# A change to a kernel

A Trainium2 kernel in raw Bass. Each change is traced through the code before it is run; then its result is given, and at the end why.

## The inputs

The reference program's inputs, by name, type and shape:

~~~text
x: float32 [16, 512, 128]
adj: float32 [16, 512, 512]
L0_gnn_W_q: float32 [128, 128]
L0_gnn_W_k: float32 [128, 128]
L0_gnn_W_v: float32 [128, 128]
L0_gnn_W_e: float32 [8, 1]
L0_gnn_W_o: float32 [128, 128]
L1_gnn_fc_w: float32 [128, 1024]
L1_gnn_fc_b: float32 [1024]
L1_gnn_q_w: float32 [128, 1]
L1_gnn_q_b: float32 [1]
L1_gnn_k_w: float32 [128, 1]
L1_gnn_k_b: float32 [1]
L1_gnn_fp_w: float32 [1024, 128]
L1_gnn_fp_b: float32 [128]
~~~

## The kernel

This version passes the check below. Parts that the changes do not touch are left out, as marked.

~~~python
import concourse.bass as bass
from concourse import mybir
from contextlib import ExitStack
def gnn_kernel(nc, x, adj, W_q, W_k, W_v, W_e, W_o, fc_w, fc_b, q_w, q_b, k_w, k_b, fp_w, fp_b, out):
    fp32 = mybir.dt.float32
    bf16 = mybir.dt.bfloat16
    i32 = mybir.dt.int32
    ALU = mybir.AluOpType
    ACT = mybir.ActivationFunctionType
    AX_X = mybir.AxisListType.X
    B, N, D = x.shape
    H = W_e.shape[0]
    HD = D // H
    P = 128
    NT = N // P
    HG = P // 32
    G = H // HG
    NEG = -1000000000.0
# ... lines 19 to 22 left out
    with ctx:
        def sb(name, shape, dt=fp32):
            return ctx.enter_context(nc.sbuf_tensor(name, shape, dt))
        def sem(name):
            return ctx.enter_context(nc.semaphore(name))
        HALF = 2 * H
        PARTS = ((0, 0), (0, 1), (1, 0), (1, 1), (0, 2), (2, 0))
        KR = HD * len(PARTS)
# ... lines 31 to 37 stand in the diff
        wkT = sb("wkT", [P, P])
        wvT = sb("wvT", [P, P])
# ... lines 40 to 47 left out
        wf = sb("wf", [P, D])
        bf = sb("bf", [P, D])
        qw = sb("qw", [P, D])
        kw = sb("kw", [P, D])
        qkcol = sb("qkcol", [P, 2])
        qkb = sb("qkb", [P, 2])
# ... lines 54 to 61 stand in the diff
        nrm = sb("nrm", [P, 2 * H])
        nab = sb("nab", [P, 2 * H])
# ... lines 64 to 66 left out
        X = sb("X", [P, NT, D])
        XR = sb("XR", [P, NT, D])
        A = [sb(f"A{i}", [P, NT, N]) for i in range(2)]
        AT = [sb(f"AT{i}", [P, 2, NT, N]) for i in range(2)]
# ... lines 71 to 74 left out
        V = [sb(f"V{i}", [P, NT, H, 32]) for i in range(2)]
        TE = [sb(f"TE{i}", [P, 2, N]) for i in range(4)]
        XT = sb("XT", [P, N])
        MX = [sb(f"MX{i}", [P, NT, 8]) for i in range(2)]
        OH = sb("OH", [P, NT, N], bf16)
        PT = [sb(f"PT{i}", [P, NT, N], bf16) for i in range(2)]
        OS = sb("OS", [P, G, N])
        RD = [sb(f"RD{i}", [P, G, NT, HG]) for i in range(2)]
        ON = sb("ON", [P, NT, H, HD])
        ONT = sb("ONT", [P, N])
        Y = sb("Y", [P, NT, D])
        ST = sb("ST", [P, NT, 6])
        MV = sb("MV", [P, 2, NT, 2])
# ... lines 88 to 90 left out
        X1 = sb("X1", [P, NT, D])
        CS = sb("CS", [P, 3, NT, D], bf16)
        CR = sb("CR", [P, NT, D])
        XB = sb("XB", [P, NT, D])
        XH = sb("XH", [P, NT, D])
        GT = sb("GT", [P, N])
        Z = sb("Z", [P, NT, D])
# ... lines 98 to 105 stand in the diff
        prod = AT[1][:, 1, 0:2, :].rearrange("p t n -> p (t n)").rearrange("p (h d) -> p h d", h=H)
        gx = X
        gadj = A[0]
# ... lines 109 to 141 left out
        bank = [ctx.enter_context(nc.psum_tensor(f"bank{i}", [P, 512], fp32)) for i in range(8)]
        S_BANK, O_BANK, M_BANK = bank[0:4], bank[4:6], bank[6:8]
        s_w = sem("s_w")
        s_c = sem("s_c")
# ... lines 146 to 153 left out
        s_bad = sem("s_bad")
        s_cnt_ps = sem("s_cnt_ps")
        s_cnt = sem("s_cnt")
        s_ord_ps = sem("s_ord_ps")
        s_flags = sem("s_flags")
# ... lines 159 to 163 left out
        out_st = sem("out_st")
        p_full = sem("p_full")
        p_act = sem("p_act")
        p_dve = sem("p_dve")
# ... lines 168 to 175 left out
        m_act = sem("m_act")
        recip = sem("recip")
# ... lines 178 to 183 stand in the diff
        t_mv = sem("t_mv")
        t_rs = sem("t_rs")
        t_x1 = sem("t_x1")
# ... lines 187 to 193 stand in the diff
        g_proj_ps = sem("g_proj_ps")
        g_proj = sem("g_proj")
# ... lines 196 to 227 left out
        def general_sync(sp):
            with sp.Fori(0, B) as b:
                needed, k = turn(sp, b)
                f = k + 1
                with sp.If(needed > 0):
                    sp.dma_start(gx[:], x[bass.ds(b, 1)].rearrange("o (t p) d -> p (o t) d", p=P)).then_inc(g_in, 16)
                    sp.dma_start(gadj[:], adj[bass.ds(b, 1)].rearrange("o (t p) n -> p (o t) n", p=P)).then_inc(g_in, 16)
                    sp.wait_ge(g_y, f)
                    sp.dma_start(out[bass.ds(b, 1)].rearrange("o (t p) d -> p (o t) d", p=P), gy[:]).then_inc(g_out, 16)
        def general_scalar(act):
            with act.Fori(0, B) as b:
                needed, k = turn(act, b)
                f = k + 1
                with act.If(needed > 0):
                    for layer in (0, 1):
                        with act.Fori(0, NT) as it:
                            t = k * NT + it
                            for h in range(H):
                                r = t * H + h
                                act.wait_ge(g_max[layer], r + 1)
                                nc.scalar.activation(gp[:], gt2[:], ACT.Exp, bias=gmax[:, 0:1],
                                                     accum_out=gsum[:, 0:1]).then_inc(g_exp[layer], 1)
                            if layer:
                                act.wait_ge(g_z, t + 1)
                                nc.scalar.activation(gln[:], gz[:], ACT.Tanh, scale=0.5).then_inc(g_sig, 1)
# ... lines 253 to 265 left out
        def general_gpsimd(pool):
            with pool.Fori(0, B) as b:
                needed, k = turn(pool, b)
                f = k + 1
                with pool.If(needed > 0):
                    for layer in (0, 1):
                        pool.wait_ge(g_var[layer], f)
                        nc.gpsimd.tensor_tensor(grstd[:], gvar[:], mhalf[:, 0:NT], ALU.pow).then_inc(g_rstd[layer], 1)
        def general_vector(dve):
            flat = lambda m: m[:].rearrange("p t n -> p (t n)")
# ... lines 276 to 375 left out
        def general_tensor(pe):
            with pe.Fori(0, B) as b:
                needed, k = turn(pe, b)
                f = k + 1
                with pe.If(needed > 0):
# ... lines 381 to 391 left out
                    with pe.Fori(0, NT) as it:
# ... lines 393 to 411 left out
                        mm(bank[4][:, 0:D], goT[:], woT[:]).then_inc(g_y_ps[0], 1)
# ... lines 413 to 425 left out
                    for h in range(H):
# ... lines 427 to 429 left out
                        mm(bank[3][:], ones[:], gdiag[:].rearrange("p t n -> p (t n)")).then_inc(g_krow_ps, 1)
# ... lines 431 to 448 left out
        class Graph:
            def __init__(self, base, off=0, eng=None, products=None):
                self.base, self.off, self.eng = base, off, eng
                self.static = isinstance(base, int)
                self.products = {} if products is None else products
            def up(self, k):
                return Graph(self.base, self.off + k, self.eng, self.products)
            def at(self, per, i, unit=1):
                if self.static:
                    return ((self.base + self.off) * per + i + 1) * unit
                if per * unit not in self.products:
                    self.products[per * unit] = self.eng.snap(self.base * (per * unit))
                return self.products[per * unit] + (self.off * per + i + 1) * unit
            @property
# ... lines 463 to 504 stand in the diff
        def mbank(name):
# ... lines 506 to 512 stand in the diff
                    pe.wait_ge(stack_in, m.at(12, 11, 16))
                for e in range(2):
# ... lines 515 to 518 left out
                    mm(S_BANK[c][:], QK[par][0:KR, 1, h, jt * P:(jt + 1) * P], QK[par][0:KR, 0, h, :]).then_inc(qk_ready, 1)
            def values(m, quad, par):
# ... lines 521 to 527 stand in the diff
                                            tile_position=(0, 32 * c))
# ... lines 529 to 537 stand in the diff
                if s == HALF - 1 and nxt:
                    scores(nx, 0, 1 - p)
                if bef and s == 1:
# ... lines 541 to 553 stand in the diff
                if s == 4 and nxt:
                    shared("q")
                    pe.wait_ge(p_act, nx.at(8, 0))
                    mm(mbank("q")[:], wqT[:], XT[:]).then_inc(p_full, 1)
                    shared("k")
                    mm(mbank("k")[:], wkT[:], XT[:]).then_inc(p_full, 1)
                if s == 5 and shared("onT", bef):
                    pe.wait_ge(normed, pv.at(2, 1))
                    for t in range(NT):
                        last = nc.tensor.transpose(mbank("onT")[:, t * P:(t + 1) * P],
                                                   ON[:, t, :, :].rearrange("p h d -> p (h d)"), ident[:])
                    last.then_inc(t_full, 1)
                if s == 6 and shared("v", nxt):
                    for t in range(NT):
# ... lines 568 to 574 stand in the diff
                def adjT(j):
                    if shared(f"a{j}", nxt):
                        pe.wait_ge(a_in, nx.at(1, 0, 16))
# ... lines 578 to 596 left out
                if s == 11:
                    if shared("t2g0", main):
                        pe.wait_ge(m_act, n.at(3, 0))
                        for t in range(NT):
                            last = nc.tensor.transpose(mbank("t2g0")[:, t * P:(t + 1) * P], OS[:, 0, t * P:(t + 1) * P],
                                                       ident[:])
                        last.then_inc(m_full, 1)
# ... lines 604 to 632 stand in the diff
                if s == 2 and bef:
                    take(8, pv_done, 7, pv, OS[:, 1, :], O_BANK[1][:], t_act)
                if s == 2 and nxt:
                    take(8, p_full, 0, nx, XT[:], mbank("xT")[:], p_act)
                if s == 4 and nxt:
                    if not (n.static and n.base + n.off == -1):
                        act.wait_ge(spl_out, n.at(1, 0, 16))
                    take(8, p_full, 1, nx, SPL[:, 0, 0, :], mbank("q")[:], p_act)
                    take(8, p_full, 2, nx, SPL[:, 1, 0, :], mbank("k")[:], p_act)
                if s == 6 and bef:
                    take(5, t_full, 1, pv, ONT[:], mbank("onT")[:], t_act)
# ... lines 644 to 653 stand in the diff
                    if s == when and nxt:
                        take(8, p_full, 4 + j, nx, AT[1 - p][:, 0, j, :], mbank(f"a{j}")[:], p_act)
                for k, when in enumerate((10, 12)):
                    if s == when and main:
# ... lines 658 to 668 stand in the diff
                h = g * HG + c
                if s == 0 and e == 0:
# ... lines 671 to 677 left out
                flat = AT[p][:].rearrange("p a t n -> p (a t n)")
                nc.vector.scalar_tensor_tensor(TE[s % 4][:, e, :], flat[:, bass.ds(signs[h] + jt * N, N)],
                                               we[:, h:h + 1], S_BANK[c][:], ALU.mult, ALU.add).then_inc(biased, 1)
            def side(s, part):
                if main and s < NT and part == 0:
                    nc.vector.max(MX[p][:, s, :], A[p][:, s, :]).then_inc(maxed, 1)
                if main and s < NT and part == 1:
                    dve.wait_ge(maxed, n.at(4, s))
                    if s == 0 and not (n.static and n.base + n.off == 0):
                        dve.wait_ge(m_full, n.up(-1).at(3, 2))
                    nc.vector.tensor_scalar(OH[:, s, :], A[p][:, s, :], MX[p][:, s, 0:1], None, ALU.is_ge).then_inc(onehot, 1)
                def norm(g, m, full, ev, per, name, rd):
                    o = mbank(name)[:].rearrange("p (t h c) -> p t h c", t=NT, h=HG)
                    if part == 0:
                        dve.wait_ge(full, m.at(per, ev))
# ... lines 693 to 705 stand in the diff
                    dve.wait_ge(p_act, nx.at(8, 1 + part))
                    nc.vector.tensor_tensor(RES[:, part, :], mbank("qk"[part])[:], SPL[:, part, 0, :],
                                            ALU.subtract).then_inc(p_dve, 1)
                if bef and (s, part) == (8, 0):
                    dve.wait_ge(t_full, pv.at(5, 2))
# ... lines 711 to 740 stand in the diff
                for part in range(2):
# ... lines 742 to 753 stand in the diff
                    pool.wait_ge(p_dve, nx.at(6, a))
                    alone(n)
                    G_.tensor_scalar(SPL[:, a, 1, :], RES[:, a, :], 1.0, 0.0, ALU.mult, ALU.add)
                    pool.drain()
                    G_.tensor_tensor(SPL[:, a, 2, :], RES[:, a, :], SPL[:, a, 1, :], ALU.subtract).then_inc(p_pool, 1)
            def scale(layer, dst, src, done):
                pool.wait_ge(t_mv, pv.at(2, layer))
                alone(n)
                G_.tensor_scalar(VAR[:, layer, :], MV[:, layer, :, 1], 1.0, EPS, ALU.mult, ALU.add)
                G_.tensor_scalar(NM[:, layer, :], MV[:, layer, :, 0], -1.0, 0.0, ALU.mult, ALU.add)
                pool.drain()
                G_.tensor_tensor(RS[:, layer, :], VAR[:, layer, :], mhalf[:, 0:NT], ALU.pow)
                pool.drain()
                for t in range(NT):
                    last = G_.tensor_scalar(dst[:, t, :], src[:, t, :], NM[:, layer, t:t + 1], RS[:, layer, t:t + 1],
                                            ALU.add, ALU.mult)
                last.then_inc(done, 1)
            def masked(j):
                if nxt:
                    pool.wait_ge(p_dve, nx.at(6, 2 + j))
# ... lines 774 to 855 stand in the diff
                sp.dma_start(X[:], rows(x, nx)).then_inc(x_in, 16)
                if not first and not second:
# ... lines 858 to 865 stand in the diff
                sp.wait_ge(spl_out, parts_out)
                if not first and not second:
                    sp.wait_ge(qk_ready, scored)
                for r, parts in enumerate(PARTS):
                    for a in range(2):
                        sp.dma_start(QK[1 - p][HD * r:HD * r + HD, a, :, :],
                                     scratch[1 - p, :, a, parts[a], :].rearrange("(h d) i -> d h i", h=H)).then_inc(stack_in, 16)
        block = ctx.enter_context(nc.Block())
        @block.sync
        def _(sp):
            for dst, src in ((wq_rows, W_q), (wk_rows, W_k), (wv_rows, W_v), (wo_rows, W_o), (fcw[:], fc_w)):
                sp.dma_start(dst, src).then_inc(s_w, 16)
            sp.dma_start(we[:], W_e.rearrange("h o -> o h").to_broadcast([P, H])).then_inc(s_w, 16)
            sp.dma_start(fcb[:], fc_b.rearrange("(o n) -> o n", o=1)).then_inc(s_w, 16)
            sp.dma_start(fcb8[:], fc_b.rearrange("(h n) -> h n", h=H)).then_inc(s_w, 16)
            sp.dma_start(fpw[:], fp_w.rearrange("(h c) n -> c h n", h=H)).then_inc(s_w, 16)
            sp.dma_start(fpb[:], fp_b.rearrange("(o n) -> o n", o=1).to_broadcast([P, D])).then_inc(s_w, 16)
            sp.dma_start(qw[:], q_w.rearrange("n o -> o n").to_broadcast([P, D])).then_inc(s_w, 16)
            sp.dma_start(kw[:], k_w.rearrange("n o -> o n").to_broadcast([P, D])).then_inc(s_w, 16)
            sp.dma_start(qkcol[:, 0:1], q_w).then_inc(s_w, 16)
            sp.dma_start(qkcol[:, 1:2], k_w).then_inc(s_w, 16)
            sp.dma_start(qkb[:, 0:1], q_b.rearrange("(o n) -> o n", o=1).to_broadcast([P, 1])).then_inc(s_w, 16)
            sp.dma_start(qkb[:, 1:2], k_b.rearrange("(o n) -> o n", o=1).to_broadcast([P, 1])).then_inc(s_w, 16)
# ... lines 889 to 900 stand in the diff
            pool.affine_select(out=tri[:, 0:B], in_=tri[:, 0:B], compare_op=ALU.not_equal, fill=1.0, base=0,
# ... lines 902 to 907 stand in the diff
            for i in range(2):
                last = pool.memset(V[i][:], 1.0)
            last.then_inc(s_vones, 1)
            pool.wait_ge(s_norm, 1)
# ... lines 912 to 925 stand in the diff
            nc.vector.tensor_scalar(wqT[:], bank[0][:, 0:P], float(HD) ** -0.5, None, ALU.mult)
            nc.vector.tensor_copy(wkT[:], bank[0][:, P:2 * P])
# ... lines 928 to 951 left out
            nc.vector.tensor_copy(gst[:, 0:1], ones[:, 0:1]).then_inc(s_fold_in, 1)
# ... lines 953 to 957 left out
            nc.vector.tensor_copy(gst[:, 0:1], ones[:, 0:1]).then_inc(s_norm, 1)
# ... lines 959 to 979 left out
            nc.vector.tensor_scalar(weok[:], gst[:, 3:4], 1e-20, None, ALU.is_ge)
            nc.vector.tensor_copy(gst[:, 0:1], ones[:, 0:1]).then_inc(s_const, 1)
            dve.drain()
# ... lines 983 to 1001 stand in the diff
            for h in range(H):
                nc.tensor.transpose(bank[1 + h // 4][:, (h % 4) * P:(h % 4 + 1) * P], fcw[:, h * D:(h + 1) * D], ident[:])
            nc.tensor.transpose(bank[3][:, 0:H], fcb8[:], ident[0:H, 0:H]).then_inc(s_wT_ps, 1)
            pe.wait_ge(s_fold_in, 1)
            for h in range(H):
                mm(bank[4][:, 0:D], fcT[:, h, :], fpw[:, h, :], h == 0, h == H - 1)
            for h in range(H):
                mm(bank[5][:, 0:D], fcB[:, h, :], fpw[:, h, :], h == 0, h == H - 1)
# ... lines 1010 to 1021 stand in the diff
    import numpy as _np
# ... lines 1023 to 1035 left out
~~~

## The check

Each version is built for the chip and then run in the instruction-level simulator with its race detector on. The run must end, and the outputs must be finite and agree with the reference within bounds. A version can fail by a data race, a semaphore race, a deadlock, NaN or inf, wrong values, a read of memory that it has not written, or a refusal by the build. The simulator fills memory that was never written with NaN and refuses most reads of bytes that still belong to an earlier tile. The race detector takes semaphore waits and drains, with what follows from them, as order. Queue order serves between TensorE's matmuls and transposes, except in the row-tile case below; on another engine it does not order a compute instruction's write after an earlier compute instruction's read, whatever the distance. It also counts as data races, when nothing orders them, two engines on one PSUM bank and 32-partition quadrant, reads included; two matmuls from different row tiles of one tiling mode into one bank and quadrant; and two Pool instructions in which different Q7 cores both read or both write the same 16 partitions, the cores being counted from each operand's start partition. A wait on an engine's compute instruction covers its earlier compute instructions. Most reads of SBUF or PSUM bytes last written under another tensor's name are refused, padding included.

## Change 1, to the kernel above

~~~diff
--- before.py
+++ after.py
@@ -31,7 +31,7 @@
         ident = sb("ident", [P, P])
         identb = sb("identb", [P, P], bf16)
         ones = sb("ones", [P, P])
-        tri = sb("tri", [B, 2 * B])
+        tri = sb("tri", [B, 2 * B + 1])
         mhalf = sb("mhalf", [P, 2 * H])
         phalf = sb("phalf", [P, 2 * H])
         wqT = sb("wqT", [P, P])
@@ -54,8 +54,11 @@
         sgn = sb("sgn", [1, 2 * H], i32)
         gapmin = sb("gapmin", [P, 1])
         wesq = sb("wesq", [P, H])
+        fine = sb("fine", [P, B])
         checks = sb("checks", [P, B])
-        flags = sb("flags", [1, 2 * B], i32)
+        denoms = sb("denoms", [P, B, G * NT * HG])
+        tops = sb("tops", [P, B, NT, 2])
+        flags = sb("flags", [1, 2 * B + 1], i32)
         fcol = sb("fcol", [B, 1])
         weok = sb("weok", [P, 1])
         nsq = sb("nsq", [P, 4 * H])
@@ -98,8 +101,9 @@
         TH = sb("TH", [P, NT, D])
         U = sb("U", [P, NT, D])
         OUT = sb("OUT", [P, NT, D])
-        CK = sb("CK", [P, 4, 2 * NT])
-        CD = sb("CD", [P, 3, G * NT * HG])
+        CD = sb("CD", [P, 1])
+        CK = [A[0][:, t, 0:B * NT * 2].rearrange("p (b t k) -> p b t k", t=NT, k=2) for t in range(4)]
+        CR2 = A[1][:, 0, :].rearrange("p (b r) -> p b r", b=B)
         wq_rows, wk_rows, wv_rows, wo_rows = (A[1][:, 0, i * P:(i + 1) * P] for i in range(4))
         fcT = A[1][:, 1:3, :].rearrange("p t n -> p (t n)").rearrange("p (h d) -> p h d", h=H)
         fcB = AT[1][:, 0, 0:2, :].rearrange("p t n -> p (t n)").rearrange("p (h d) -> p h d", h=H)
@@ -178,6 +182,7 @@
         normed = sem("normed")
         t_full = sem("t_full")
         t_act = sem("t_act")
+        t_th = sem("t_th")
         t_y = sem("t_y")
         t_z = sem("t_z")
         t_u = sem("t_u")
@@ -187,7 +192,6 @@
         t_cs = sem("t_cs")
         t_xb = sem("t_xb")
         t_out = sem("t_out")
-        t_ck = sem("t_ck")
         g_in = sem("g_in")
         g_xT_ps = sem("g_xT_ps")
         g_xT = sem("g_xT")
@@ -463,42 +467,32 @@
             def index(self):
                 return bass.ds(self.base + self.off, 1)
         def bodies(eng, body):
-            body(Graph(0, -1), 1, True, False, False)
-            body(Graph(0), 0, True, True, False)
-            with eng.Fori(1, B - 2, 2) as n:
-                odd = Graph(n, 0, eng)
-                body(odd, 1, True, True, True)
-                body(odd.up(1), 0, True, True, True)
-            body(Graph(B - 1), 1, False, True, True)
-            body(Graph(B), 0, False, False, True)
+            def peeled(m):
+                body(Graph(m), m % 2, *(0 <= m + rel < B for rel in (1, 0, -1, -2)))
+            for m in (-1, 0, 1):
+                peeled(m)
+            with eng.Fori(2, B - 3, 2) as n:
+                even = Graph(n, 0, eng)
+                body(even, 0, True, True, True, True)
+                body(even.up(1), 1, True, True, True, True)
+            for m in range(B - 2, B + 2):
+                peeled(m)
         USES = (
-            ("xT", 0, p_act, 0, 8, 1), ("t2g1", 1, normed, 1, 2, -1), ("q", 0, p_dve, 0, 6, 1), ("k", 1, p_dve, 1, 6, 1),
-            ("onT", 0, t_act, 1, 4, -1), ("v", 1, p_act, 3, 8, 1), ("wo", 0, t_y, 0, 1, -1), ("a0", 1, p_act, 4, 8, 1),
-            ("a1", 0, p_act, 5, 8, 1), ("oh0", 1, m_act, 1, 3, 0), ("t2g0", 0, normed, 0, 2, 0), ("a2", 1, p_act, 6, 8, 1),
-            ("oh1", 0, m_act, 2, 3, 0), ("gather", 1, t_act, 2, 4, -1), ("a3", 0, p_act, 7, 8, 1), ("fold", 1, t_z, 0, 1, -1))
+            ("fold", 1, t_z, 0, 1, -2), ("xT", 0, p_act, 0, 8, 1), ("t2g1", 1, normed, 1, 2, -1), ("q", 0, p_dve, 0, 6, 1),
+            ("k", 1, p_dve, 1, 6, 1), ("onT", 0, t_act, 1, 3, -1), ("v", 1, p_act, 3, 8, 1), ("wo", 0, t_y, 0, 1, -1),
+            ("a0", 1, p_act, 4, 8, 1), ("a1", 0, p_act, 5, 8, 1), ("oh0", 1, m_act, 1, 3, 0), ("t2g0", 0, normed, 0, 2, 0),
+            ("a2", 1, p_act, 6, 8, 1), ("oh1", 0, m_act, 2, 3, 0), ("a3", 1, p_act, 7, 8, 1), ("gather", 0, t_act, 2, 3, -1))
         NAMES = [u[0] for u in USES]
-        def exists(rel, n, has_next, has_before, main):
-            return {1: has_next, 0: main, -1: has_before}[rel]
-        def bank_free(pe, name, n, has_next, main, has_before):
+        def bank_free(pe, name, n):
             i = NAMES.index(name)
-            flags_now = {1: has_next, 0: main, -1: has_before}
-            for back in range(i - 2, -1, -2):
-                _, _, s, ev, per, rel = USES[back]
-                if flags_now[rel]:
-                    pe.wait_ge(s, n.up(rel).at(per, ev))
-                    return
-            if n.static:
-                m = n.base + n.off - 1
-                flags_then = {1: -1 <= m < B - 1, 0: 0 <= m < B, -1: 1 <= m}
-                if m < -1:
-                    return
-            else:
-                flags_then = {1: True, 0: True, -1: False}
-            for back in range(len(USES) - 1 - ((len(USES) - 1 - i) % 2), -1, -2):
-                _, _, s, ev, per, rel = USES[back]
-                if flags_then[rel]:
-                    pe.wait_ge(s, n.up(rel - 1).at(per, ev))
-                    return
+            for turn_back in (0, 1):
+                first_back = i - 2 if turn_back == 0 else len(USES) - 1 - ((len(USES) - 1 - i) % 2)
+                for back in range(first_back, -1, -2):
+                    _, _, s, ev, per, rel = USES[back]
+                    m = n.up(rel - turn_back)
+                    if not m.static or 0 <= m.base + m.off < B:
+                        pe.wait_ge(s, m.at(per, ev))
+                        return
         def rows(src, m):
             src = src[m.index] if not m.static else src[m.base + m.off:m.base + m.off + 1]
             return src.rearrange("o (t p) d -> p (o t) d", p=P)
@@ -506,7 +500,7 @@
             return M_BANK[USES[NAMES.index(name)][1]]
         def mm(o, l, r, start=True, stop=True):
             return nc.tensor.matmul(o, l, r, start=start, stop=stop)
-        def fast_tensor(pe, n, p, nxt, main, bef):
+        def fast_tensor(pe, n, p, nxt, main, bef, bef2):
             def scores(m, s, par):
                 g, jt, hp = s // (2 * NT), (s // 2) % NT, s % 2
                 if s == 0:
@@ -521,7 +515,7 @@
                 g, jt = quad // NT, quad % NT
                 pe.wait_ge(exped, m.at(HALF, 2 * quad + 1))
                 if jt == 0 and not (m.static and m.base + m.off == 0):
-                    pe.wait_ge(*((m_act, m.up(-1).at(3, 0)) if g == 0 else (t_act, m.up(-1).at(4, 0))))
+                    pe.wait_ge(*((m_act, m.up(-1).at(3, 0)) if g == 0 else (t_act, m.up(-1).at(3, 0))))
                 for c in range(HG):
                     last = nc.tensor.matmul(O_BANK[g][32 * c:32 * c + 32, :], V[par][:, jt, g * HG + c, :],
                                             TE[(2 * quad + c // 2) % 4][:, c % 2, :], start=jt == 0, stop=jt == NT - 1,
@@ -529,9 +523,9 @@
                 last.then_inc(pv_done, 1)
             def shared(name, when=True):
                 if when:
-                    bank_free(pe, name, n, nxt, main, bef)
+                    bank_free(pe, name, n)
                 return when
-            nx, pv = n.up(1), n.up(-1)
+            nx, pv, pv2 = n.up(1), n.up(-1), n.up(-2)
             for s in range(HALF):
                 if main and s < HALF - 1:
                     scores(n, s + 1, p)
@@ -541,13 +535,18 @@
                     values(pv, 2 * NT - 1, 1 - p)
                 if main and s >= 3 and s % 2:
                     values(n, (s - 3) // 2, p)
+                if s == 1 and shared("fold", bef2):
+                    pe.wait_ge(t_act, pv2.at(3, 2))
+                    for t in range(NT):
+                        last = mm(mbank("fold")[:, t * P:(t + 1) * P], GT[:, t * P:(t + 1) * P], wf[:])
+                    last.then_inc(t_full, 1)
                 if s == 2 and shared("xT", nxt):
                     pe.wait_ge(x_in, nx.at(1, 0, 16))
                     for t in range(NT):
                         last = nc.tensor.transpose(mbank("xT")[:, t * P:(t + 1) * P], X[:, t, :], ident[:])
                     last.then_inc(p_full, 1)
                 if s == 3 and shared("t2g1", bef):
-                    pe.wait_ge(t_act, pv.at(4, 0))
+                    pe.wait_ge(t_act, pv.at(3, 0))
                     for t in range(NT):
                         last = nc.tensor.transpose(mbank("t2g1")[:, t * P:(t + 1) * P], OS[:, 1, t * P:(t + 1) * P], ident[:])
                     last.then_inc(t_full, 1)
@@ -568,7 +567,7 @@
                         last = mm(mbank("v")[:, t * P:(t + 1) * P], XT[:, t * P:(t + 1) * P], wvT[:])
                     last.then_inc(p_full, 1)
                 if s == 7 and shared("wo", bef):
-                    pe.wait_ge(t_act, pv.at(4, 1))
+                    pe.wait_ge(t_act, pv.at(3, 1))
                     for t in range(NT):
                         last = mm(mbank("wo")[:, t * P:(t + 1) * P], ONT[:, t * P:(t + 1) * P], woT[:])
                     last.then_inc(t_full, 1)
@@ -604,29 +603,30 @@
                     adjT(2)
                 if s == 12:
                     onehotT(1)
-                    if shared("gather", bef):
-                        pe.wait_ge(t_cs, pv.at(1, 0))
-                        pe.wait_ge(m_act, pv.at(3, 2))
-                        for k in range(3):
-                            for j in range(NT):
-                                last = mm(mbank("gather")[:], CS[:, k, j, :], PT[1 - p][:, j, :], k == 0 and j == 0,
-                                          k == 2 and j == NT - 1)
-                        last.then_inc(t_full, 1)
                 if s == 13:
                     adjT(3)
-                    if shared("fold", bef):
-                        pe.wait_ge(t_act, pv.at(4, 2))
-                        for t in range(NT):
-                            last = mm(mbank("fold")[:, t * P:(t + 1) * P], GT[:, t * P:(t + 1) * P], wf[:])
+                if s >= 13 and bef:
+                    k = s - 13
+                    if k == 0:
+                        shared("gather")
+                        pe.wait_ge(m_act, pv.at(3, 2))
+                    pe.wait_ge(t_cs, pv.at(3, k))
+                    for j in range(NT):
+                        last = mm(mbank("gather")[:], CS[:, k, j, :], PT[1 - p][:, j, :], k == 0 and j == 0,
+                                  k == 2 and j == NT - 1)
+                    if k == 2:
                         last.then_inc(t_full, 1)
-        def fast_scalar(act, n, p, nxt, main, bef):
-            nx, pv = n.up(1), n.up(-1)
+                if bef and not nxt and not main and s == 10:
+                    pe.wait_ge(s_bad, 1)
+                    mm(S_BANK[0][0:B, 0:1], checks[:], ones[:, 0:1]).then_inc(s_cnt_ps, 1)
+                    pe.wait_ge(s_cnt, 1)
+                    mm(S_BANK[1][0:1, 0:2 * B + 1], fcol[:], tri[:]).then_inc(s_ord_ps, 1)
+        def fast_scalar(act, n, p, nxt, main, bef, bef2):
+            nx, pv, pv2 = n.up(1), n.up(-1), n.up(-2)
             def take(per, sem_, ev, m, out_, in_, done):
                 act.wait_ge(sem_, m.at(per, ev))
                 nc.scalar.copy(out_, in_).then_inc(done, 1)
             for s in range(HALF):
-                if s == 13 and bef:
-                    take(5, t_full, 3, pv, GT[:], mbank("gather")[:], t_act)
                 if main:
                     act.wait_ge(biased, n.at(2 * HALF, 2 * s + 1))
                     nc.scalar.activation(TE[s % 4][:], TE[s % 4][:], ACT.Exp).then_inc(exped, 1)
@@ -644,10 +644,8 @@
                 if s == 7 and nxt:
                     act.wait_ge(p_full, nx.at(8, 3))
                     act.wait_ge(s_vones, 1)
-                    for t in range(NT):
-                        last = nc.scalar.copy(V[1 - p][:, t, :, 0:HD],
-                                              mbank("v")[:, t * P:(t + 1) * P].rearrange("p (h d) -> p h d", h=H))
-                    last.then_inc(p_act, 1)
+                    nc.scalar.copy(V[1 - p][:, :, :, 0:HD].rearrange("p t h d -> p (t h) d"),
+                                   mbank("v")[:].rearrange("p (h d) -> p h d", d=HD)).then_inc(p_act, 1)
                 if s == 10 and main:
                     take(8, pv_done, 3, n, OS[:, 0, :], O_BANK[0][:], m_act)
                 for j, when in enumerate((8, 9, 11, 13)):
@@ -658,11 +656,55 @@
                         act.wait_ge(m_full, n.at(3, 2 * k))
                         nc.scalar.copy(PT[p][:, 2 * k:2 * k + 2, :].rearrange("p t n -> p (t n)"),
                                        mbank(f"oh{k}")[:].bitcast(bf16)).then_inc(m_act, 1)
-                if s == 14 and bef:
-                    act.wait_ge(t_z, pv.at(1, 0))
-                    nc.scalar.activation(TH[:], Z[:], ACT.Tanh, scale=0.5).then_inc(t_act, 1)
-        def fast_vector(dve, n, p, nxt, main, bef):
-            nx, pv = n.up(1), n.up(-1)
+                if s == 3 and bef2:
+                    act.wait_ge(t_z, pv2.at(1, 0))
+                    nc.scalar.activation(TH[:], Z[:], ACT.Tanh, scale=0.5).then_inc(t_th, 1)
+                if s == 15 and bef:
+                    take(5, t_full, 3, pv, GT[:], mbank("gather")[:], t_act)
+        def which_need_general(dve):
+            m2, b2, l2, w2 = CK
+            dve.drain()
+            nc.vector.tensor_scalar(m2, tops[:], -1.0, 1.0, ALU.mult, ALU.add)
+            dve.drain()
+            nc.vector.tensor_scalar(b2, m2, NEG, None, ALU.mult)
+            dve.drain()
+            nc.vector.tensor_scalar(w2, b2, 0.0, None, ALU.max)
+            nc.vector.tensor_scalar(m2, b2, 0.0, None, ALU.min)
+            dve.drain()
+            nc.vector.tensor_scalar(l2, m2, 0.01, None, ALU.mult)
+            nc.vector.tensor_tensor(b2, w2, m2, ALU.subtract)
+            dve.drain()
+            nc.vector.tensor_tensor(l2, l2, w2, ALU.add)
+            nc.vector.tensor_tensor(b2[:, :, :, 0], b2[:, :, :, 0], b2[:, :, :, 1], ALU.add)
+            dve.drain()
+            nc.vector.tensor_tensor(l2[:, :, :, 0], l2[:, :, :, 0], l2[:, :, :, 1], ALU.subtract)
+            nc.vector.tensor_scalar(b2[:, :, :, 0], b2[:, :, :, 0], 2.0 ** -21, None, ALU.mult)
+            dve.drain()
+            nc.vector.tensor_scalar(b2[:, :, :, 0], b2[:, :, :, 0], gapmin[:, 0:1], None, ALU.add)
+            dve.drain()
+            nc.vector.tensor_tensor(w2[:, :, :, 0], l2[:, :, :, 0], b2[:, :, :, 0], ALU.is_ge)
+            nc.vector.tensor_scalar(CR2, denoms[:], 1e20, None, ALU.is_le)
+            dve.drain()
+            nc.vector.scalar_tensor_tensor(CR2, denoms[:], 1e-30, CR2, ALU.is_ge, ALU.mult)
+            nc.vector.tensor_reduce(checks[:], w2[:, :, :, 0], AX_X, ALU.min)
+            dve.drain()
+            nc.vector.tensor_reduce(fine[:], CR2, AX_X, ALU.min)
+            nc.vector.tensor_scalar(checks[:], checks[:], weok[:, 0:1], None, ALU.mult)
+            dve.drain()
+            nc.vector.tensor_tensor(checks[:], checks[:], fine[:], ALU.mult)
+            dve.drain()
+            nc.vector.tensor_scalar(checks[:], checks[:], -1.0, 1.0, ALU.mult, ALU.add).then_inc(s_bad, 1)
+            dve.wait_ge(s_cnt_ps, 1)
+            nc.vector.tensor_scalar(fcol[:], S_BANK[0][0:B, 0:1], 0.5, None, ALU.is_ge).then_inc(s_cnt, 1)
+            dve.wait_ge(s_ord_ps, 1)
+            nc.vector.tensor_copy(flags[:], S_BANK[1][0:1, 0:2 * B + 1]).then_inc(s_flags, 1)
+        def where_needed(eng, general):
+            eng.wait_ge(s_flags, 1)
+            how_many = eng.value_load(flags[0:1, 2 * B:2 * B + 1], min_val=0, max_val=B)
+            with eng.If(how_many > 0):
+                general(eng)
+        def fast_vector(dve, n, p, nxt, main, bef, bef2):
+            nx, pv, pv2 = n.up(1), n.up(-1), n.up(-2)
             def bias(s, e):
                 g, jt, hp = s // (2 * NT), (s // 2) % NT, s % 2
                 c = 2 * hp + e
@@ -693,13 +735,17 @@
                         nc.vector.reciprocal(rd[:, g, :, :], o[:, :, :, HD]).then_inc(recip, 1)
                     else:
                         dve.wait_ge(recip, m.at(2, g))
-                        for t in range(NT):
-                            last = nc.vector.tensor_tensor(
-                                ON[:, t, g * HG:(g + 1) * HG, :], o[:, t, :, 0:HD],
-                                rd[:, g, t, :].rearrange("p (h o) -> p h o", o=1).to_broadcast([P, HG, HD]), ALU.mult)
-                        last.then_inc(normed, 1)
+                        nc.vector.tensor_tensor(
+                            ON[:, :, g * HG:(g + 1) * HG, :], o[:, :, :, 0:HD],
+                            rd[:, g, :, :].rearrange("p t (h o) -> p t h o", o=1).to_broadcast([P, NT, HG, HD]),
+                            ALU.mult).then_inc(normed, 1)
                 if s == 4 and bef:
                     norm(1, pv, t_full, 0, 5, "t2g1", RD[1 - p])
+                if (s, part) == (5, 0) and bef:
+                    nc.vector.tensor_copy(denoms[:, pv.index, :].rearrange("p o r -> p (o r)"),
+                                          RD[1 - p][:].rearrange("p g t h -> p (g t h)"))
+                if (s, part) == (4, 0) and main:
+                    nc.vector.tensor_copy(tops[:, n.index, :, :].rearrange("p o t k -> p (o t) k"), MX[p][:, :, 0:2])
                 if s == 12 and main:
                     norm(0, n, m_full, 1, 3, "t2g0", RD[p])
                 if s == 5 and nxt:
@@ -711,30 +757,29 @@
                     dve.wait_ge(xr_in, pv.at(1, 0, 16))
                     nc.vector.tensor_tensor(Y[:].rearrange("p t d -> p (t d)"), mbank("wo")[:],
                                             XR[:].rearrange("p t d -> p (t d)"), ALU.add).then_inc(t_y, 1)
-                if bef and (s, part) in ((8, 1), (15, 1)):
-                    layer = int(s == 15)
-                    src = (Y, U)[layer]
-                    dve.wait_ge(*((t_y, pv.at(1, 0)) if layer == 0 else (t_u, pv.at(1, 0))))
-                    for t in range(NT):
-                        nc.vector.bn_stats(ST[:, t, :], src[:, t, :])
-                if bef and ((s, part) == (9, 0) or (s, part) == (15, 1)):
-                    layer = int(s == 15)
-                    dve.drain()
-                    for t in range(NT):
-                        last = nc.vector.bn_aggr(MV[:, layer, t, :], ST[:, t, :])
-                    last.then_inc(t_mv, 1)
+                for layer, src, m, made, stats_at, mean_at, when in (
+                        (0, Y, pv, t_y, (8, 1), (9, 0), bef), (1, U, pv2, t_u, (5, 1), (6, 1), bef2)):
+                    if when and (s, part) == stats_at:
+                        dve.wait_ge(made, m.at(1, 0))
+                        for t in range(NT):
+                            nc.vector.bn_stats(ST[:, t, :], src[:, t, :])
+                    if when and (s, part) == mean_at:
+                        dve.drain()
+                        for t in range(NT):
+                            last = nc.vector.bn_aggr(MV[:, layer, t, :], ST[:, t, :])
+                        last.then_inc(t_mv, 1)
                 for j, when in enumerate(((9, 1), (10, 1), (12, 0), (14, 1))):
                     if nxt and (s, part) == when:
                         dve.wait_ge(p_act, nx.at(8, 4 + j))
                         nc.vector.tensor_scalar(MT[:, j, :], AT[1 - p][:, 0, j, :], 0.0, -BIG, ALU.is_equal,
                                                 ALU.mult).then_inc(p_dve, 1)
-                if bef and (s, part) == (14, 0):
-                    dve.wait_ge(t_full, pv.at(5, 4))
-                    dve.wait_ge(t_xb, pv.at(1, 0))
+                if bef2 and (s, part) == (2, 1):
+                    dve.wait_ge(t_full, pv2.at(5, 4))
+                    dve.wait_ge(t_xb, pv2.at(1, 0))
                     nc.vector.tensor_tensor(Z[:].rearrange("p t d -> p (t d)"), mbank("fold")[:],
                                             XB[:].rearrange("p t d -> p (t d)"), ALU.add).then_inc(t_z, 1)
-                if bef and (s, part) == (15, 0):
-                    dve.wait_ge(t_act, pv.at(4, 3))
+                if bef2 and (s, part) == (5, 0):
+                    dve.wait_ge(t_th, pv2.at(1, 0))
                     nc.vector.scalar_tensor_tensor(U[:].rearrange("p t d -> p (t d)"), TH[:].rearrange("p t d -> p (t d)"), 0.5,
                                                    XH[:].rearrange("p t d -> p (t d)"), ALU.mult, ALU.add).then_inc(t_u, 1)
             for s in range(HALF):
@@ -742,12 +787,14 @@
                     if main:
                         bias(s, part)
                     side(s, part)
-        def fast_gpsimd(pool, n, p, nxt, main, bef):
-            nx, pv = n.up(1), n.up(-1)
+                    if bef and not nxt and not main and (s, part) == (9, 0):
+                        which_need_general(dve)
+        def fast_gpsimd(pool, n, p, nxt, main, bef, bef2):
+            nx, pv, pv2 = n.up(1), n.up(-1), n.up(-2)
             G_ = nc.gpsimd
             def alone(m):
                 if not m.static:
-                    G_.tensor_tensor(CD[:, 0, 0:1], mhalf[:, 0:1], mhalf[:, 0:1], ALU.mult)
+                    G_.tensor_tensor(CD[:], mhalf[:, 0:1], mhalf[:, 0:1], ALU.mult)
             flat = lambda m: m[:].rearrange("p t d -> p (t d)")
             if nxt:
                 for a in range(2):
@@ -774,82 +821,41 @@
                     G_.tensor_tensor(AT[1 - p][:, 1, j, :], AT[1 - p][:, 0, j, :], MT[:, j, :], ALU.subtract)
                     pool.drain()
                     G_.tensor_tensor(AT[1 - p][:, 0, j, :], AT[1 - p][:, 0, j, :], MT[:, j, :], ALU.add).then_inc(p_pool, 1)
-            if bef:
-                q = 1 - p
-                m2 = CK[:, 0, :].rearrange("p (t k) -> p t k", t=NT)
-                b2 = CK[:, 1, :].rearrange("p (t k) -> p t k", t=NT)
-                l2 = CK[:, 2, :].rearrange("p (t k) -> p t k", t=NT)
-                w2 = CK[:, 3, :].rearrange("p (t k) -> p t k", t=NT)
-                G_.tensor_scalar(m2, MX[q][:, :, 0:2], -1.0, 1.0, ALU.mult, ALU.add)
-                pool.drain()
-                G_.tensor_scalar(b2, m2, NEG, 0.0, ALU.mult, ALU.add)
-                pool.drain()
-                G_.tensor_scalar(w2, b2, 0.0, 0.0, ALU.max, ALU.add)
-                G_.tensor_scalar(m2, b2, 0.0, 0.0, ALU.min, ALU.add)
-                pool.drain()
-                G_.tensor_scalar(l2, m2, 0.01, 0.0, ALU.mult, ALU.add)
-                pool.wait_ge(recip, pv.at(2, 1))
-                G_.tensor_tensor(b2, w2, m2, ALU.subtract)
-                pool.drain()
-                G_.tensor_tensor(l2, l2, w2, ALU.add)
-                G_.tensor_tensor(b2[:, :, 0], b2[:, :, 0], b2[:, :, 1], ALU.add)
-                pool.drain()
-                G_.tensor_tensor(l2[:, :, 0], l2[:, :, 0], l2[:, :, 1], ALU.subtract)
-                G_.tensor_scalar(b2[:, :, 0], b2[:, :, 0], 2.0 ** -21, gapmin[:, 0:1], ALU.mult, ALU.add)
-                pool.drain()
-                G_.tensor_tensor(l2[:, :, 0], l2[:, :, 0], b2[:, :, 0], ALU.subtract)
-                pool.drain()
-                G_.tensor_scalar(w2[:, :, 0], l2[:, :, 0], 0.0, None, ALU.is_ge)
-                r = RD[q][:].rearrange("p g t h -> p (g t h)")
-                G_.tensor_scalar(CD[:, 0, :], r, 1e20, None, ALU.is_le)
-                G_.tensor_scalar(CD[:, 1, :], r, 1e-30, None, ALU.is_ge)
-                pool.drain()
-                G_.tensor_tensor(CD[:, 2, :], CD[:, 0, :], CD[:, 1, :], ALU.mult)
-                pool.drain()
-                for half_ in (16, 8, 4):
-                    G_.tensor_tensor(CD[:, 2, 0:half_], CD[:, 2, 0:half_], CD[:, 2, half_:2 * half_], ALU.mult)
-                    pool.drain()
-                G_.tensor_tensor(w2[:, :, 0], w2[:, :, 0], CD[:, 2, 0:NT], ALU.mult)
-                pool.drain()
-                G_.tensor_tensor(w2[:, 0:2, 0], w2[:, 0:2, 0], w2[:, 2:4, 0], ALU.mult)
-                pool.drain()
-                bcol = checks[:, pv.base + pv.off:pv.base + pv.off + 1] if pv.static else checks[:, bass.ds(pv.base + pv.off, 1)]
-                G_.tensor_tensor(bcol, w2[:, 0:1, 0], w2[:, 1:2, 0], ALU.mult).then_inc(t_ck, 1)
+            if bef2:
+                if not (pv2.static and pv2.base + pv2.off == 0):
+                    pool.wait_ge(out_st, pv2.up(-1).at(1, 0, 16))
+                scale(1, OUT, U, t_out)
+                pool.wait_ge(t_out, pv2.at(1, 0))
+                pool.dma_start(rows(out, pv2), OUT[:]).then_inc(out_st, 16)
             if bef:
                 scale(0, X1, Y, t_x1)
                 pool.drain()
-                G_.tensor_scalar(flat(CS[:, 0]), flat(X1), 1.0, 0.0, ALU.mult, ALU.add)
+                G_.tensor_scalar(flat(CS[:, 0]), flat(X1), 1.0, 0.0, ALU.mult, ALU.add).then_inc(t_cs, 1)
                 pool.drain()
                 G_.tensor_tensor(flat(CR), flat(X1), flat(CS[:, 0]), ALU.subtract)
                 pool.drain()
-                G_.tensor_scalar(flat(CS[:, 1]), flat(CR), 1.0, 0.0, ALU.mult, ALU.add)
+                G_.tensor_scalar(flat(CS[:, 1]), flat(CR), 1.0, 0.0, ALU.mult, ALU.add).then_inc(t_cs, 1)
                 pool.drain()
                 G_.tensor_tensor(flat(CS[:, 2]), flat(CR), flat(CS[:, 1]), ALU.subtract).then_inc(t_cs, 1)
-                for t in range(NT):
-                    G_.tensor_tensor(XB[:, t, :], X1[:, t, :], bf[:], ALU.add)
+            masked(0)
+            if bef:
+                G_.tensor_tensor(XB[:], X1[:], bf[:].rearrange("p (o d) -> p o d", o=1).to_broadcast([P, NT, D]), ALU.add)
                 G_.tensor_scalar(flat(XH), flat(X1), 1.0, 0.5, ALU.mult, ALU.add).then_inc(t_xb, 1)
-            masked(0)
-            masked(1)
-            if bef:
-                scale(1, OUT, U, t_out)
-                pool.wait_ge(t_out, pv.at(1, 0))
-                pool.dma_start(rows(out, pv), OUT[:]).then_inc(out_st, 16)
-            masked(2)
-            masked(3)
-            if bef:
-                pool.wait_ge(out_st, pv.at(1, 0, 16))
-        def fast_sync(sp, n, p, nxt, main, bef):
-            nx, pv = n.up(1), n.up(-1)
+            for j in range(1, NT):
+                masked(j)
+        def fast_sync(sp, n, p, nxt, main, bef, bef2):
+            nx, pv, pv2 = n.up(1), n.up(-1), n.up(-2)
             first = n.static and n.base + n.off == -1
             second = n.static and n.base + n.off == 0
             at = lambda m, *a: m.at(*a) if m.static else sp.snap(m.at(*a))
+            pv_first = pv.static and pv.base + pv.off == 0
             if nxt:
                 x_free = at(n, 8, 0)
                 parts_made, parts_out = at(nx, 6, 1), at(nx, 1, 0, 16)
                 if not first and not second:
                     onehots, scored = at(n.up(-1), 4, 3), at(n, 2 * HALF, 0)
-            if bef:
-                y_made = at(pv, 1, 0)
+            if bef and not pv_first:
+                added = at(pv2, 1, 0)
             if nxt:
                 if not first:
                     sp.wait_ge(p_full, x_free)
@@ -858,8 +864,9 @@
                     sp.wait_ge(onehot, onehots)
                 sp.dma_start(A[1 - p][:], rows(adj, nx)).then_inc(a_in, 16)
             if bef:
+                if not pv_first:
+                    sp.wait_ge(t_y, added)
                 sp.dma_start(XR[:], rows(x, pv)).then_inc(xr_in, 16)
-                sp.wait_ge(t_y, y_made)
             if nxt:
                 sp.wait_ge(p_pool, parts_made)
                 sp.dma_start(scratch[1 - p], SPL[:]).then_inc(spl_out, 16)
@@ -889,12 +896,11 @@
             bodies(sp, lambda *a: fast_sync(sp, *a))
             last = Graph(B - 1)
             sp.wait_ge(out_st, last.at(1, 0, 16))
-            sp.wait_ge(s_flags, 1)
-            general_sync(sp)
+            where_needed(sp, general_sync)
         @block.gpsimd
         def _(pool):
             pool.memset(ident[:], 0.0).then_inc(s_c, 1)
-            pool.memset(tri[:], 0.0).then_inc(s_c, 1)
+            pool.memset(tri[:, 0:2 * B], 0.0).then_inc(s_c, 1)
             pool.wait_ge(s_c, 2)
             pool.affine_select(out=ident[:], in_=ident[:], compare_op=ALU.not_equal, fill=1.0, base=0,
                                pattern=[[-1, P]], channel_multiplier=1).then_inc(s_c, 1)
@@ -902,6 +908,7 @@
                                pattern=[[-1, B]], channel_multiplier=1).then_inc(s_c, 1)
             pool.affine_select(out=tri[:, B:2 * B], in_=tri[:, B:2 * B], compare_op=ALU.is_ge, fill=1.0, base=0,
                                pattern=[[-1, B]], channel_multiplier=1).then_inc(s_c, 1)
+            pool.memset(tri[:, 2 * B:2 * B + 1], 1.0).then_inc(s_c, 1)
             pool.memset(ones[:], 1.0).then_inc(s_c, 1)
             pool.memset(mhalf[:], -0.5).then_inc(s_c, 1)
             pool.memset(phalf[:], 0.5).then_inc(s_c, 1)
@@ -912,14 +919,12 @@
             nc.gpsimd.tensor_tensor(nrm[:, 0:2 * H], nsq[:, 0:2 * H], phalf[:], ALU.pow).then_inc(s_root, 1)
             pool.wait_ge(s_const, 1)
             bodies(pool, lambda *a: fast_gpsimd(pool, *a))
-            pool.wait_ge(s_flags, 1)
-            general_gpsimd(pool)
+            where_needed(pool, general_gpsimd)
         @block.scalar
         def _(act):
             act.wait_ge(s_const, 1)
             bodies(act, lambda *a: fast_scalar(act, *a))
-            act.wait_ge(s_flags, 1)
-            general_scalar(act)
+            where_needed(act, general_scalar)
         @block.vector
         def _(dve):
             dve.wait_ge(s_wT_ps, 1)
@@ -983,19 +988,10 @@
             for h in range(H):
                 signs.append(dve.value_load(sgn[0:1, h:h + 1], min_val=0, max_val=NT * N))
             bodies(dve, lambda *a: fast_vector(dve, *a))
-            dve.wait_ge(t_ck, Graph(B - 1).at(1, 0))
-            nc.vector.tensor_scalar(checks[:], checks[:], weok[:, 0:1], None, ALU.mult)
-            dve.drain()
-            nc.vector.tensor_scalar(checks[:], checks[:], -1.0, 1.0, ALU.mult, ALU.add).then_inc(s_bad, 1)
-            dve.wait_ge(s_cnt_ps, 1)
-            nc.vector.tensor_scalar(fcol[:], bank[0][0:B, 0:1], 0.5, None, ALU.is_ge).then_inc(s_cnt, 1)
-            dve.wait_ge(s_ord_ps, 1)
-            nc.vector.tensor_copy(flags[:], bank[1][0:1, 0:2 * B]).then_inc(s_flags, 1)
-            dve.wait_ge(s_flags, 1)
-            general_vector(dve)
+            where_needed(dve, general_vector)
         @block.tensor
         def _(pe):
-            pe.wait_ge(s_c, 8)
+            pe.wait_ge(s_c, 9)
             pe.wait_ge(s_w, 16 * WEIGHT_LOADS)
             for i, w in enumerate((wq_rows, wk_rows, wv_rows, wo_rows)):
                 nc.tensor.transpose(bank[0][:, i * P:(i + 1) * P], w, ident[:])
@@ -1010,12 +1006,7 @@
             mm(bank[6][:, 0:4 * H], ones[:], nsq[:]).then_inc(s_fold_ps, 1)
             pe.wait_ge(s_const, 1)
             bodies(pe, lambda *a: fast_tensor(pe, *a))
-            pe.wait_ge(s_bad, 1)
-            mm(bank[0][0:B, 0:1], checks[:], ones[:, 0:1]).then_inc(s_cnt_ps, 1)
-            pe.wait_ge(s_cnt, 1)
-            mm(bank[1][0:1, 0:2 * B], fcol[:], tri[:]).then_inc(s_ord_ps, 1)
-            pe.wait_ge(s_flags, 1)
-            general_tensor(pe)
+            where_needed(pe, general_tensor)
 _INS = ['x', 'adj', 'L0_gnn_W_q', 'L0_gnn_W_k', 'L0_gnn_W_v', 'L0_gnn_W_e', 'L0_gnn_W_o', 'L1_gnn_fc_w', 'L1_gnn_fc_b',
         'L1_gnn_q_w', 'L1_gnn_q_b', 'L1_gnn_k_w', 'L1_gnn_k_b', 'L1_gnn_fp_w', 'L1_gnn_fp_b']
 def kernel(**inputs):
~~~

### Trace

1. Hunks in order.
- `tri` gains a column, `flags` becomes [1, 2B+1], and `fine`, `denoms` [P,B,32] and `tops` [P,B,NT,2] are new.
- `CK` becomes four views of `A[0]`, `CR2` a view of `A[1]`, and `CD` is [P,1].
- `t_th` is added and `t_ck` dropped.
- `bodies` peels m=-1,0,1 and B-2..B+1, loops over 2..B-3, and passes `bef2`.
- `USES` is reordered with fold first (rel -2). `bank_free` is rewritten.
- Tensor: fold moves to s==1 for `pv2`, gather is spread over s 13..15, `t_act` goes from 4 to 3 per graph, and the count matmuls move inside the last turns.
- Scalar: TH goes to s==3 (`pv2`, `t_th`), GT to s==15, and the V copy becomes one instruction.
- Vector: `which_need_general`, `where_needed`, the denoms/tops copies, a single ON multiply, and Z, U and layer-1 statistics moved to `bef2`.
- Pool: checks removed, `scale(1, ...)` and the output DMA under `bef2` at the front, `t_cs` incremented three times, XB in one instruction.
- Sync: the XR load waits for `t_y` of `pv2`.
- `s_c` goes from 8 to 9.

2. Sizes. `CR2` splits N by B into r, which must match `G * NT * HG`. With D=P=128, N=512 and H=8, HD=16, KR=96, G=2, NT=4 and HG=4. So r=32 and B=16. The `CK` views use 16*4*2=128 of 512 columns. The shapes agree.

3. Turns. The peeled turns are -1, 0, 1. `Fori(2, 13, 2)` gives 2,4,...,12 and covers 2..13. Then come 14..17. Parity is m%2 throughout. `bef2` first holds at m=2 (graph 0) and last at m=17 (graph 15). Coverage is complete.

4. `s_c`: two memsets, three affine_selects, the new one-column memset, and ones, mhalf and phalf make 9, matching `pe.wait_ge(s_c, 9)`. The last column of `tri` is all ones, so `fcol` times it gives the count. The memset of `tri[:, 0:2 * B]` covers both selected regions.

5. Bank rotation. The indices in `USES` alternate bank 1, 0, 1, ... from fold to gather. Does gather, open over s=13..15, share bank 0 with anything? a3 is now on bank 1. The next bank-0 use is xT at s=2 of the following turn, where `bank_free` goes back to index 15: `t_act` of n-2 at (3,2), the GT copy. At n=1 that graph is -1, so it falls to oh1 of graph 0. Fold in turn 16 falls through to oh0 of graph 15, and in turn 17 to t2g1 of graph 15. Each is the real predecessor.

6. `t_full` per graph g: t2g1, onT, wo and gather in turn g+1, and fold in turn g+2 at s=1, before t2g1 of g+1 at s=3. The order matches 5 per graph. `t_act` is OS, ONT, GT: three, and every printed wait uses 3. `t_th` is one per graph and is waited with `pv2.at(1, 0)`.

7. `t_mv` has two increments per graph, both now in different turns. Vector does layer 1 for `pv2` at (6,1) and layer 0 for `pv` at (9,0). By hand:
- turn 1: layer 0 of graph 0 → 1;
- turn 2: layer 1 of graph 0 → 2, layer 0 of graph 1 → 3;
- turn 3: layer 1 of graph 1 → 4, layer 0 of graph 2 → 5.
In general turn m ends at 2m-1.

8. Who waits on it? `scale`, lying between two hunks and so unaltered, begins `pool.wait_ge(t_mv, pv.at(2, layer))`. It has no graph argument and closes over `pv = n.up(-1)`. The new call is `scale(1, OUT, U, t_out)` under `if bef2`. At turn 2, pv is graph 1, so `at(2, 1)` is (1*2+1+1) = 4. The intended statistics (graph 0, layer 1) stand at 2, and turn 2 never goes above 3.

9. Does the 4 simply arrive later, from turn 3? Pool stands before `scale(0, X1, Y, t_x1)` of turn 2, so `t_cs` for graph 1 has not been incremented. Tensor in turn 2 at s=13 reaches `pe.wait_ge(t_cs, pv.at(3, k))` with pv=1, k=0: value 4. `t_cs` holds 3 from graph 0, so tensor stops. Fold of graph 1 belongs to turn 3 on the tensor engine. Vector in turn 3 at (2,1) needs `dve.wait_ge(t_full, pv2.at(5, 4))` for graph 1, and it also needs new scores in `bias`. Vector therefore cannot reach (6,1) of turn 3, where `t_mv` becomes 4. The cycle is Pool → vector turn 3 → tensor fold → gather → `t_cs` → Pool.

10. Could an earlier `t_mv` increment fill the gap? The printed ones are only the two in the new loop. Turn 17 alone would hang as well: pv=16 gives 34, while 16 graphs make 32. An unseen setup increment is nowhere suggested.

11. Is turn 2 reached? In turns -1, 0 and 1 `bef2` is false. Turn 1 uses `scale(0)`, waiting pv=0: 1, which vector provides at (9,0). The XR load for graph 0 has no wait and precedes `t_y`; nothing used XR before. `t_cs` reaches 3 in turn 1 and gather completes, GT at s=15. In turn 2 fold runs at s=1, Z at (2,1) with `t_xb` of graph 0 given in turn 1, TH at s=3, U at (5,0), statistics at (5,1) and the mean at (6,1). Nothing blocks before Pool's wait.

12. Early hazards. The `tops` copy at (4,0) reads MX after `maxed` of s=3 was waited at (3,1). The next write of that MX is two turns on, after waits on later `maxed` increments, and those cover the read. The `denoms` copy at (5,0) follows the `recip` wait at (4,1); RD is rewritten by the next turn's s=12, after this turn's own `recip` wait at (12,1) covers the copy.

13. Operands. The ON multiply has three free dimensions, and the Trainium skill's VectorE scalar-operand page names three 3-D patterns for tensor_tensor. It has one PSUM input, o; rd lies in SBUF. The V copy merges t and h, since 8*32 equals the t step of 256. XB's broadcast has step 0 in t. These look legal.

14. The late check in turn 16 (A views, drains between dependent instructions, S_BANK idle) lies after the stall and would not be reached. New SBUF bytes are about 2.5 KiB per partition; the total cannot be formed from the printed lines.

15. Weighing. The riskier-looking changes, bank rotation and gather spread over three steps, close by `bank_free` and the three `t_cs` increments. The layer-1 `scale` wait names the wrong graph, asks for 4 when 3 is the most attainable, and sits in a closed cycle on every schedule. The forecast is a deadlock in turn 2.

Verdict before the run: it deadlocks (chance of passing: 3 in 100).

### Result

The version deadlocked.

~~~text
DeadlockException: Deadlock detected!
simulate(): machine quiescent with 17 timeline(s) still parked — deadlock:
  Core 0: PL waits for DVE, DVE waits for PE, PE waits for PL.
  The program has branches, so an instruction said to be still to come may never run.
  Core 0: PL is stuck at I-492 (TensorTensor, kernel.py:797): t_mv (Sem141) is 3 and must be >= 4. DVE I-2819 (BNStatsAggregate, kernel.py:769) adds 1 on each pass of its loop, and DVE is stuck in that loop at I-8855; 10 more instructions would add to it.
  Core 0:
~~~

## Trying a fix

Step 8 of the trace found it: PL's `t_mv` wait uses `pv` for layer 1 too, hence 4 against the 3 reached in turn 2 (step 7). The wait must name the scaled graph: `pv` for layer 0, `pv2` for layer 1. `scale` holds the only such line.

~~~diff
--- before.py
+++ after.py
@@ -805,5 +805,5 @@
                     G_.tensor_tensor(SPL[:, a, 2, :], RES[:, a, :], SPL[:, a, 1, :], ALU.subtract).then_inc(p_pool, 1)
             def scale(layer, dst, src, done):
-                pool.wait_ge(t_mv, pv.at(2, layer))
+                pool.wait_ge(t_mv, (pv, pv2)[layer].at(2, layer))
                 alone(n)
                 G_.tensor_scalar(VAR[:, layer, :], MV[:, layer, :, 1], 1.0, EPS, ALU.mult, ALU.add)
~~~

In turn 2 Pool now asks for 2, then for 3, which vector supplies at (6,1) and (9,0); turn 17 asks for 32, the final total. The shorter wait still orders `CS` after the previous gather, through fold, Z, U and the statistics. `XB` and `XH` are rewritten after their readers, and `ST` is covered by the `t_y` wait. Left-out lines and the late check in turn 16, never reached before, remain the risk. Chance of passing: 82 in 100.

The patched version passed the check.

The pass confirms that the wait index was the fault and that the late check in turn 16 holds within the bounds; the version was not run on a chip. The patch cures the fault: each layer waits for its own graph's statistics, and nothing is given up. The forecast's `ST` clause covers the write at (8,1); the one at (5,1) is ordered by the `t_th` wait at (5,0). No other printed place needs mending.

## Why change 1 failed

A helper that closes over a graph name is right only while all its callers serve that graph. The old code called `scale` for both layers under `bef`, so the fixed `pv` was right there; this change moved layer 1 to `pv2` and left the helper alone.

The count that a wait needs is the increment after which its data is ready. For the layer-1 read of `MV` in turn 2 that is the second one.

A chip would hang too, since the Trainium skill's hang page gives unsatisfiable semaphore waits as a cause of hangs.

The trace in hindsight. The forecast was right. Steps 7 and 8 decided it. One detail does not hold to the end: step 7's general 2m-1 fits turns 1 to 16, since turn 17 adds layer 1 of graph 15 alone and ends at 32. Nothing in the forecast rests on it.

Step 9 routes the ring through fold in turn 3. Vector likely parks earlier, at the last score pair of turn 2, because tensor stops at s = 13 with scores issued only up to pair 14; the score wait is in left-out lines.

Step 10 rested on unseen setup lines, and the printed value 3 settles it. Its count for turn 17, 34 against 32, is correct but not run. The bank order of step 5, the operands of step 13 and the late check of step 14 stand unchanged in the patched version, which passed. B = 16 came from shapes.

To carry over. When a pipeline stage is moved one turn later, check every helper that closes over the old graph name, and compute the wait value it asks for in the first turn the stage runs against what the producer has signalled by then.
